# A change to a kernel

A Trainium2 kernel in raw Bass. Each change is traced through the code before it is run; then its result is given, and at the end why.

## The inputs

From the reference program:

~~~python
kernel_name = 'mk_hybrid_d2_jaxref_r8_55c7af'
~~~

The reference program's inputs, by name, type and shape:

~~~text
L0_attn_a_x: float32 [8, 256, 128]
L0_attn_a_W_f: float32 [384, 128]
L0_attn_a_b_f: float32 [384]
L0_attn_a_W_down: float32 [128, 192]
L0_attn_b_Wqkv: float32 [384, 128]
L0_attn_b_bqkv: float32 [384]
L0_attn_b_Wproj: float32 [128, 128]
L0_attn_b_bproj: float32 [128]
L0_attn_b_focal_alpha: float32 [1]
L0_attn_b_focal_gamma: float32 [1]
L0_ffn_wqkv: float32 [24, 128]
L0_ffn_w1: float32 [8, 704, 128]
L0_ffn_w2: float32 [8, 128, 352]
L1_attn_a_norm_weight: float32 [128]
L1_attn_a_w_qkv: float32 [384, 128]
L1_attn_a_temperature: float32 [8, 1, 1]
L1_attn_a_w_out: float32 [128, 128]
L1_attn_b_Wq: float32 [128, 1024]
L1_attn_b_Wkv: float32 [128, 2048]
L1_attn_b_Wo: float32 [1024, 128]
L1_attn_b_bo: float32 [128]
L1_attn_b_rel_emb: float32 [32, 16]
L1_ffn_ln_w: float32 [128]
L1_ffn_ln_b: float32 [128]
L1_ffn_router_w: float32 [128, 8]
L1_ffn_gate_w: float32 [8, 128, 256]
L1_ffn_up_w: float32 [8, 128, 256]
L1_ffn_down_w: float32 [8, 256, 128]
L1_ffn_sh_gate: float32 [128, 256]
L1_ffn_sh_up: float32 [128, 256]
L1_ffn_sh_down: float32 [256, 128]
~~~

## The kernel

This version passes the check below. Parts that the changes do not touch are left out, as marked.

~~~python
from contextlib import ExitStack
import numpy as np
# ... lines 3 to 9 stand in the diff
P = 128
B, N, D = 8, 256, 128
TOKENS = B * N
TILES = TOKENS // P
TPB = N // P
CH = 512
CHUNKS = TOKENS // CH
TPC = CH // P
BPC = CH // N
HEADS = 16
TOP_E = 8
UNROLL = 4
FAR = 1e30
GRU_E = 192
GRU_H = GRU_E // 2
F0 = 352
F1 = 256
F0_BLOCKS = [(0, 128), (128, 128), (256, 96)]
# ... lines 28 to 30 left out
def mean_key_bucket():
    rel = np.arange(-N, N)
    n = -rel
    half = BUCKETS // 2
    ret = (n < 0).astype(np.int64) * half
    n = np.abs(n)
    exact = half // 2
    ratio = np.log(np.maximum(n, 1).astype(np.float32) / np.float32(exact))
    large = exact + (ratio / np.float32(np.log(128 / exact)) * np.float32(half - exact)).astype(np.int32)
    bucket = ret + np.where(n < exact, n, np.minimum(large, half - 1))
    return (bucket[None, :] == np.arange(BUCKETS)[:, None]).astype(np.float32)
# ... lines 42 to 44 left out
def route_constants():
    p = np.arange(P)
    parts = {
        "below": p[:, None] < p[None, :],
        "iota": np.tile(p, (P, 1)),
        "partition": p[:, None],
        "pair_tile": np.tile(np.arange(2 * TILES) + 1, (P, 1)),
        "of_tile": np.tile(P * np.arange(41), (P, 1)),
        "expert_from_end": np.tile(np.arange(TOP_E) - TOP_E, (P, 1)),
    }
    return np.concatenate([parts[name] for name, _ in ROUTE_PARTS], axis=1).astype(np.float32)
class Chain:
    def __init__(self, engine, sem):
        self.engine, self.sem, self.n = engine, sem, 0
    def __call__(self, instruction):
        self.n += 1
        instruction.then_inc(self.sem, 1)
        self.engine.wait_ge(self.sem, self.n)
class Core:
    def __init__(self, nc, ctx, inputs, whole=None):
        self.nc, self.ctx, self.inp = nc, ctx, inputs
# ... lines 66 to 73 left out
        self.xnT = self.sb("stream_nT", [P, TOKENS])
        self.ident = self.sb("identity", [P, P])
# ... lines 76 to 79 left out
        self.rel_table = nc.dram_tensor("rel_table", [HEADS, 2 * N], F32)
# ... lines 81 to 87 left out
        self.bank = [ctx.enter_context(nc.psum_tensor(f"bank{i}", [P, 512], F32)) for i in range(8)]
    def sb(self, name, shape, dt=F32):
        return self.ctx.enter_context(self.nc.sbuf_tensor(name, shape, dt))
    def sem(self, name):
        return self.nc.alloc_semaphore(name)
def layer_core(core, tag):
    own = Core(core.nc, ExitStack(), core.inp, core)
    own.ctx.enter_context(core.nc.cleanup_on_exit())
    own.tag = tag
    return own
def bcast(ap, axis, n):
    ap = ap.unsqueeze(axis)
    shape = list(ap.shape)
    shape[axis] = n
    return ap.to_broadcast(shape)
class Norm:
    def __init__(self, core, second=None, weight=None, bias=None):
        c = self.c = core
        self.second, self.weight, self.bias = second, weight, bias
        t = core.tag
        self.stats = c.sb(t + "stats", [P, TILES, 6])
        self.small = c.sb(t + "norm_small", [P, 8, TILES])
        self.stats_done = c.sem(t + "stats_done")
        self.step = c.sem(t + "norm_step")
        self.var_ready = c.sem(t + "var_ready")
        self.std_ready = c.sem(t + "std_ready")
        self.xn_done = c.sem(t + "xn_done")
        self.turned = c.sem(t + "turned")
        self.xnT_done = c.sem(t + "xnT_done")
        if second == "ln":
            self.keep = c.sb(t + "norm_keep", [P, 2, TILES])
            self.kept, self.x_kept = c.sem(t + "kept"), c.sem(t + "x_kept")
    def vector(self, dve):
# ... lines 121 to 127 left out
        link = Chain(dve, self.step)
# ... lines 129 to 148 left out
        for i in range(CHUNKS):
# ... lines 150 to 153 left out
            part = c.xn[:, i * TPC:(i + 1) * TPC, :]
# ... lines 155 to 169 left out
    def scalar(self, act):
        c, s = self.c, self.small
        act.wait_ge(self.var_ready, 1)
        act.activation(s[:, 3, :], s[:, 2, :], ACT.Sqrt, bias=c.eps[:, 0:1], scale=1.0 / D).then_inc(self.std_ready, 1)
        if self.second:
            eps = c.eps[:, 1:2] if self.second == "rms" else c.eps[:, 0:1]
            act.wait_ge(self.var_ready, 2)
            act.activation(s[:, 6, :], s[:, 5, :], ACT.Sqrt, bias=eps).then_inc(self.std_ready, 1)
        for i in range(CHUNKS):
            act.wait_ge(self.turned, i + 1)
            act.activation(c.xnT[:, i * CH:(i + 1) * CH], c.bank[i % 2][:, :], ACT.Copy).then_inc(self.xnT_done, 1)
    def tensor(self, pe):
        c = self.c
        for i in range(CHUNKS):
            pe.wait_ge(self.xn_done, i + 1)
            if i >= 2:
                pe.wait_ge(self.xnT_done, i - 1)
            for j in range(TPC):
                ins = pe.transpose(c.bank[i % 2][:, j * P:(j + 1) * P], c.xn[:, i * TPC + j, :], c.ident[:, :])
            ins.then_inc(self.turned, 1)
# ... lines 190 to 193 left out
        loaded, made = c.sem("x_loaded"), c.sem("consts_made")
# ... lines 195 to 199 left out
        block = c.ctx.enter_context(nc.Block())
        @block.sync
        def _(sp):
            xv = c.inp["x"].rearrange("b (t p) d -> p (b t) d", p=P)
            for i in range(CHUNKS):
                sp.dma_start(c.x[:, i * TPC:(i + 1) * TPC, :], xv[:, i * TPC:(i + 1) * TPC, :]).then_inc(loaded, 16)
            sp.dma_start(c.consts[:, :], c.inp["route_consts"]).then_inc(consts_loaded, 16)
            sp.dma_start(emb[:, :], c.inp["rel_emb"]).then_inc(emb_loaded, 16)
            sp.dma_start(onehot[:, :], c.inp["rel_onehot"]).then_inc(emb_loaded, 16)
            sp.wait_ge(table_read, 1)
            sp.dma_start(c.rel_table.ap(), table[:, :]).then_inc(table_stored, 16)
            sp.wait_ge(table_stored, 16)
            src = bass.AP(c.rel_table, 1, [[1, P], [2 * N, HEADS], [1, N + P]])
            sp.dma_start(c.rel_flip[:, :, :], src).then_inc(c.flip_loaded, 16)
            sp.wait_ge(consts_loaded, 16)
            sp.wait_ge(loaded, 16 * CHUNKS)
        @block.tensor
        def _(pe):
            pe.wait_ge(emb_loaded, 32)
            pe.matmul(c.bank[0][0:HEADS, :], emb[:, :], onehot[:, :], start=True, stop=True).then_inc(table_done, 1)
        @block.vector
        def _(dve):
            dve.wait_ge(table_done, 1)
            dve.tensor_copy(table[:, :], c.bank[0][0:HEADS, :]).then_inc(table_read, 1)
        @block.gpsimd
        def _(pool):
            pool.memset(c.ident[:, :], 0.0).then_inc(made, 1)
            pool.memset(c.ones[:, :], 1.0).then_inc(made, 1)
            pool.memset(c.eps[:, 0:1], 1e-5).then_inc(made, 1)
            pool.memset(c.eps[:, 1:2], 1e-6).then_inc(made, 1)
            pool.memset(c.flip[:, :], 0.0).then_inc(made, 1)
            pool.wait_ge(made, 5)
            pool.affine_select(out=c.flip[:, :], in_=c.flip[:, :], compare_op=ALU.not_equal, fill=1.0,
                               base=1 - P, pattern=[[1, P]], channel_multiplier=1).then_inc(made, 1)
            pool.affine_select(out=c.ident[:, :], in_=c.ident[:, :], compare_op=ALU.not_equal, fill=1.0,
                               base=0, pattern=[[-1, P]], channel_multiplier=1).then_inc(made, 1)
            pool.wait_ge(made, 7)
# ... lines 237 to 240 left out
        block = c.ctx.enter_context(c.nc.Block())
        @block.sync
        def _(sp):
            ov = out.rearrange("b (t p) d -> p (b t) d", p=P)
            for i in range(CHUNKS):
                sp.dma_start(ov[:, i * TPC:(i + 1) * TPC, :], c.x[:, i * TPC:(i + 1) * TPC, :]).then_inc(stored, 16)
            sp.wait_ge(stored, 16 * CHUNKS)
# ... lines 248 to 252 left out
        norm = Norm(c)
# ... lines 254 to 262 left out
        loaded = c.sem("gru_loaded")
# ... lines 264 to 269 left out
        block = c.ctx.enter_context(nc.Block())
# ... lines 271 to 273 left out
        def _(sp):
            sp.dma_start(wf[:, :, :], c.inp["gru_wf"]).then_inc(loaded, 16)
            sp.dma_start(wd[:, :, :], c.inp["gru_wd"]).then_inc(loaded, 16)
            sp.dma_start(bf[:, :], c.inp["gru_bf"]).then_inc(loaded, 16)
# ... lines 278 to 302 left out
        def _(act):
            norm.scalar(act)
            act.wait_ge(loaded, 48)
            act.wait_ge(negated, 1)
            for s in range(STEPS):
                h, k = s % 2, s % 2
                if s >= 2:
                    act.wait_ge(scanned, s - 1)
                act.wait_ge(kz_done, s + 1)
                act.activation(coef[:, k, :], kz(s)[0:GRU_H, :], ACT.Sigmoid, bias=nbf[:, h:h + 1],
                               scale=-1.0).then_inc(gates_done, 1)
                act.activation(zed[:, k, :], kz(s)[0:GRU_H, :], ACT.Sigmoid, bias=bf[:, h:h + 1]).then_inc(gates_done, 1)
                act.wait_ge(hx_done, s + 1)
                act.activation(sig[:, k, :], hx(s)[0:GRU_H, :], ACT.Sigmoid, bias=bf[:, 2 + h:3 + h]).then_inc(gates_done, 1)
                act.activation(rel[:, k, :], hx(s)[0:GRU_H, :], ACT.Relu, bias=bf[:, 2 + h:3 + h]).then_inc(gates_done, 1)
# ... lines 318 to 342 left out
def moe_layer(core, tag, top_k, blocks, w_router, w_up, w_down, router):
# ... lines 344 to 349 left out
    PAIRS = top_k * TILES
    SLOT_TILES = -(-(top_k * TOKENS + TOP_E * (P - 1)) // P // UNROLL) * UNROLL
    SPARE = top_k * TOKENS
    STEPS_BEFORE, STEPS_IN_LOOP = 3, (SLOT_TILES - 4) // UNROLL
    with c.ctx:
        lw = c.sb(tag + "lnw", [P, D]) if top1 else None
        lb = c.sb(tag + "lnb", [P, D]) if top1 else None
        norm = Norm(c, "ln" if top1 else None, lw[:, :] if top1 else None, lb[:, :] if top1 else None)
# ... lines 358 to 368 left out
        slot, row, col = (c.sb(tag + n, [P, PAIRS]) for n in ("slot", "slot_row", "slot_tile"))
# ... lines 370 to 377 left out
        full, pad, wrap = (c.sb(tag + n, [P, SLOT_TILES]) for n in ("full", "pad", "wrap"))
# ... lines 379 to 397 left out
        routed, d_step = c.sem(tag + "routed"), c.sem(tag + "d_step")
# ... lines 399 to 404 left out
        xg_turned, xgT_done, up_done, silu_done, mul_done, hid_turned, hidT_done, down_done, y_done = (
            c.sem(tag + n) for n in ("xg_turned", "xgT_done", "up_done", "silu_done", "mul_done", "hid_turned",
                                     "hidT_done", "down_done", "y_done"))
        back_loaded = [c.sem(tag + f"back_loaded{i}") for i in range(CHUNKS)]
        block = c.ctx.enter_context(nc.Block())
# ... lines 410 to 635 left out
        def _(dve):
# ... lines 637 to 745 left out
            for i in range(CHUNKS):
                dve.wait_ge(back_loaded[i], 16 * top_k)
                if top1:
                    if i == 0:
                        dve.wait_ge(sh_added, CHUNKS)
                    part = c.x[:, i * TPC:(i + 1) * TPC, :]
# ... lines 752 to 758 left out
def channel_layer(core):
    c = layer_core(core, "chan_")
    nc = c.nc
    with c.ctx:
        nw = c.sb("chan_nw", [P, D])
        norm = Norm(c, "rms", nw[:, :])
        wqk = c.sb("chan_wqk", [P, 2 * D])
        wv, wo = c.sb("chan_wv", [P, D]), c.sb("chan_wo", [P, D])
# ... lines 767 to 776 left out
        loaded, masked = c.sem("chan_loaded"), c.sem("chan_masked")
# ... lines 778 to 783 left out
        y_done, y_added = c.sem("chan_y_done"), c.sem("chan_y_added")
        block = c.ctx.enter_context(nc.Block())
        @block.sync
        def _(sp):
            sp.dma_start(nw[:, :], c.inp["chan_nw"].partition_broadcast(P)).then_inc(loaded, 16)
            sp.dma_start(wqk[:, :], c.inp["chan_wqk"]).then_inc(loaded, 16)
            sp.dma_start(wv[:, :], c.inp["chan_wv"]).then_inc(loaded, 16)
            sp.dma_start(wo[:, :], c.inp["chan_wo"]).then_inc(loaded, 16)
            sp.dma_start(temp[:, :], c.inp["chan_temp"]).then_inc(loaded, 16)
        @block.gpsimd
        def _(pool):
            pool.memset(mask[:, :], 0.0).then_inc(masked, 1)
            pool.wait_ge(masked, 1)
            for n, (sign, base) in enumerate(((1, 0), (-1, CHD - 1))):
                m = mask[:, :].rearrange("p (h j) -> p h j", j=CHD)
                pool.affine_select(out=m, in_=m, compare_op=ALU.is_ge, fill=-FAR, base=base,
                                   pattern=[[-sign * CHD, D // CHD], [0, CHD]], channel_multiplier=sign).then_inc(masked, 1)
                pool.wait_ge(masked, n + 2)
        @block.tensor
        def _(pe):
            norm.tensor(pe)
            pe.wait_ge(loaded, 80)
# ... lines 806 to 818 left out
            for b in range(B):
                pe.wait_ge(norm.xnT_done, b // BPC + 1)
# ... lines 821 to 839 left out
            for i in range(CHUNKS):
# ... lines 841 to 844 left out
                if i == 0:
                    pe.wait_ge(gram_read, B)
# ... lines 847 to 850 left out
                ins.then_inc(y_done, 1)
        @block.scalar
        def _(act):
            norm.scalar(act)
            for b in range(B):
# ... lines 856 to 858 left out
                src = c.bank[2 + b % 2][:, :].rearrange("p (t n) -> p t n", t=TPB)
                act.activation(qk[:, b % 2, :, :], src, ACT.Copy).then_inc(qk_read, 1)
                act.activation(sq[:, b % 2, :, :], src, ACT.Square).then_inc(qk_read, 1)
            act.wait_ge(gram_read, B)
            act.activation(gram[:, :, D:GN], gram[:, :, D:GN], ACT.Sqrt).then_inc(rooted, 1)
            act.wait_ge(loaded, 80)
            act.activation(temp[:, :], temp[:, :], ACT.Exp).then_inc(rooted, 1)
            act.wait_ge(scored, 1)
            act.activation(att[:, :, :], att[:, :, :], ACT.Exp).then_inc(exped, 1)
# ... lines 868 to 875 left out
        @block.vector
        def _(dve):
            dve.wait_ge(loaded, 80)
            norm.vector(dve)
            for b in range(B):
                dve.wait_ge(gram_done, b + 1)
                dve.tensor_copy(gram[:, b, :], c.bank[4 + b % 2][:, 0:GN]).then_inc(gram_read, 1)
            link = Chain(dve, step)
            rk, rq = gram[:, :, D:2 * D], gram[:, :, 2 * D]
            dve.wait_ge(rooted, 2)
            link(dve.tensor_scalar(gram[:, :, D:GN], gram[:, :, D:GN], 1e-12, None, ALU.max))
            link(dve.reciprocal(gram[:, :, D:GN], gram[:, :, D:GN]))
            link(dve.tensor_scalar(rq, rq, temp[:, 0:1], None, ALU.mult))
            link(dve.tensor_tensor(att[:, :, :], gram[:, :, 0:D], bcast(rq, 2, D), ALU.mult))
            link(dve.tensor_tensor(att[:, :, :], att[:, :, :], rk, ALU.mult))
            dve.wait_ge(masked, 3)
            link(dve.tensor_tensor(att[:, :, :], att[:, :, :], bcast(mask[:, :], 1, B), ALU.add))
            link(dve.tensor_reduce(m8[:, :], att[:, :, :], AX.X, ALU.max))
            dve.tensor_tensor(att[:, :, :], att[:, :, :], bcast(m8[:, :], 2, D), ALU.subtract).then_inc(scored, 1)
            dve.wait_ge(exped, 1)
            link(dve.tensor_reduce(m8[:, :], att[:, :, :], AX.X, ALU.add))
            link(dve.reciprocal(m8[:, :], m8[:, :]))
            dve.tensor_tensor(att[:, :, :], att[:, :, :], bcast(m8[:, :], 2, D), ALU.mult).then_inc(att_done, 1)
            for i in range(CHUNKS):
                dve.wait_ge(y_done, i + 1)
# ... lines 901 to 906 stand in the diff
    focal = kind == "foc_"
    HD = 8 if focal else 64
    PAD = 32 if focal else 64
    HPB = P // PAD
    NBLK = HEADS // HPB
    VC = HEADS * PAD
    NV = VC // CH
    SCALE = HD ** -0.5
    BUF = 4
    T_LAG, AV_LAG = 3, 4
    SLOTS = HEADS + AV_LAG
    with c.ctx:
        norm = Norm(c)
        wq, wk = c.sb(kind + "wq", [P, NBLK, P]), c.sb(kind + "wk", [P, NBLK, P])
        wv, wo = c.sb(kind + "wv", [P, VC]), c.sb(kind + "wo", [P, NBLK, D])
        bo = c.sb(kind + "bo", [1, D])
        if focal:
            bq, bk, bv = c.sb("foc_bq", [P, NBLK]), c.sb("foc_bk", [P, NBLK]), c.sb("foc_bv", [1, VC])
            alpha, gamma = c.sb("foc_alpha", [P, 1]), c.sb("foc_gamma", [P, 1])
            shift = c.sb("foc_shift", [P, BUF, TPB])
            z1, zpow, junk = c.sb("foc_z1", [P, BUF, TPB]), c.sb("foc_zpow", [P, BUF, TPB]), c.sb("foc_e1", [P, 2, N])
            t_den = c.sb("foc_den", [P, BUF, TPB])
        else:
            rel_bias = c.sb("rel_bias", [P, HEADS, N + P])
            flipped, bias_ready = c.sem("rel_flipped"), c.sem("rel_bias_ready")
            FLIPS = HEADS * (N + P) // CH
        xb = c.sb(kind + "xb", [P, N])
        qT, kT = c.sb(kind + "qT", [P, NBLK, N]), c.sb(kind + "kT", [P, NBLK, N])
        v = c.sb(kind + "v", [P, TPB, VC])
        prob = c.sb(kind + "prob", [P, BUF, TPB, N])
        probT = c.sb(kind + "probT", [P, 2, TPB, N])
        oT = c.sb(kind + "oT", [P, NBLK, N])
        nmax, z, rz = (c.sb(kind + n, [P, BUF, TPB]) for n in ("nmax", "z", "rz"))
        loaded, xb_ready, proj_done = c.sem(kind + "loaded"), c.sem(kind + "xb_ready"), c.sem(kind + "proj_done")
        q_proj, k_proj, v_proj = c.sem(kind + "q_proj"), c.sem(kind + "k_proj"), c.sem(kind + "v_proj")
        q_ready, k_ready, v_ready = c.sem(kind + "q_ready"), c.sem(kind + "k_ready"), c.sem(kind + "v_ready")
        s_done, max_done, s_read = c.sem(kind + "s_done"), c.sem(kind + "max_done"), c.sem(kind + "s_read")
# ... lines 944 to 948 left out
        av_done, o_read = c.sem(kind + "av_done"), c.sem(kind + "o_read")
        y_done, y_added = c.sem(kind + "y_done"), c.sem(kind + "y_added")
        block = c.ctx.enter_context(nc.Block())
# ... lines 952 to 954 left out
        o_bank = lambda blk: c.bank[4 + blk % 2]
# ... lines 956 to 958 left out
        def _(sp):
            names = [(wq, "wq"), (wk, "wk"), (wv, "wv"), (bo, "bo")]
            if focal:
                names += [(bq, "bq"), (bk, "bk"), (bv, "bv")]
            for tile, name in names:
                src = c.inp[kind + name]
                dst = tile[:, :] if len(tile.shape) == 2 else tile[:, :, :].rearrange("p a b -> p (a b)")
                sp.dma_start(dst, src).then_inc(loaded, 16)
            sp.dma_start(wo[:, :, :], c.inp[kind + "wo"]).then_inc(loaded, 16)
            if focal:
                sp.dma_start(alpha[:, :], c.inp["foc_alpha"].partition_broadcast(P)).then_inc(loaded, 16)
                sp.dma_start(gamma[:, :], c.inp["foc_gamma"].partition_broadcast(P)).then_inc(loaded, 16)
        @block.gpsimd
        def _(pool):
            pool.wait_ge(norm.xnT_done, CHUNKS)
            pool.wait_ge(loaded, NLOAD)
            with pool.Fori(0, B) as b:
                pool.wait_ge(proj_done, b + 1)
                pool.tensor_copy(xb[:, :], c.xnT[:, bass.ds(b * N, N)]).then_inc(xb_ready, 1)
                for h in range(HEADS):
                    k = h % BUF
                    if focal:
                        pool.wait_ge(exp_done, b * HEADS + (h + 1))
                        pool.tensor_tensor(zpow[:, k, :], z1[:, k, :], gamma[:, 0:1].to_broadcast([P, TPB]),
                                           ALU.pow).then_inc(zpow_done, 1)
                    pool.wait_ge(rz_done, b * HEADS + (h + 1))
                    pool.sem_inc(waited[1], 1)
# ... lines 986 to 992 left out
        def _(pe):
# ... lines 994 to 1001 left out
            pe.wait_ge(loaded, NLOAD)
            pe.wait_ge(norm.xnT_done, CHUNKS)
            if not focal:
                pe.wait_ge(bias_ready, FLIPS)
            pe.sem_inc(proj_done, 1)
            with pe.Fori(0, B) as b:
                pe.wait_ge(xb_ready, b + 1)
                for i in range(NBLK):
                    if i >= 2:
                        pe.wait_ge(q_ready, b * NBLK + (i - 1))
                        pe.wait_ge(k_ready, b * NBLK + (i - 1))
                    pe.matmul(c.bank[i % 2][:, 0:N], wq[:, i, :], xb[:, :], start=True, stop=True).then_inc(q_proj, 1)
                    pe.matmul(c.bank[2 + i % 2][:, 0:N], wk[:, i, :], xb[:, :], start=True, stop=True).then_inc(k_proj, 1)
                for n in range(TPB * NV):
                    t, cc = n // NV, n % NV
                    if n >= 2:
                        pe.wait_ge(v_ready, b * (TPB * NV) + (n - 1))
# ... lines 1019 to 1028 left out
                for s in range(SLOTS):
                    if s < HEADS:
                        h, blk, r = s, s // HPB, (s % HPB) * PAD
# ... lines 1032 to 1047 left out
                    if 0 <= s - AV_LAG < HEADS:
                        h = s - AV_LAG
                        blk, r = h // HPB, (h % HPB) * PAD
# ... lines 1051 to 1067 left out
        def turn_out(eng, b, h):
            eng.wait_ge(pt_done, b * HEADS + (h + 1))
            if h >= 2:
                eng.wait_ge(av_done, b * HEADS + (h - 1))
            return probT[:, h % 2, :, :], halves(pt_bank(h))
        @block.scalar
        def _(act):
# ... lines 1075 to 1081 left out
            with act.Fori(0, B) as b:
                for i in range(NBLK):
                    act.wait_ge(k_proj, b * NBLK + (i + 1))
                    src = c.bank[2 + i % 2][:, 0:N]
# ... lines 1086 to 1094 left out
                for s in range(HEADS + T_LAG):
                    if s < HEADS:
                        h, k = s, s % BUF
                        act.wait_ge(max_done, b * HEADS + (h + 1))
                        if focal:
                            for t in range(TPB):
                                act.activation(junk[:, t, :], s_bank(h)[:, t * N:(t + 1) * N], ACT.Exp,
                                               bias=nmax[:, k, t:t + 1], accum_out=z1[:, k, t:t + 1])
                            if h >= BUF:
                                act.wait_ge(pt_done, b * HEADS + (h - BUF + 1))
                            for t in range(TPB):
                                ins = act.activation(prob[:, k, t, :], s_bank(h)[:, t * N:(t + 1) * N], ACT.Exp,
                                                     bias=shift[:, k, t:t + 1], scale=gamma[:, 0:1],
                                                     accum_out=z[:, k, t:t + 1])
                            ins.then_inc(exp_done, 1)
                            act.wait_ge(exp_done, b * HEADS + (h + 1))
                            act.sem_inc(s_read, 1)
                        else:
                            for t in range(TPB):
                                ins = act.activation(prob[:, k, t, :], prob[:, k, t, :], ACT.Exp,
                                                     bias=nmax[:, k, t:t + 1], scale=-1.0,
                                                     accum_out=z[:, k, t:t + 1])
                            ins.then_inc(exp_done, 1)
                    h = s - T_LAG
                    if not focal and 0 <= h < HEADS and h % 2 == 0:
                        dst, src = turn_out(act, b, h)
                        act.activation(dst, src, ACT.Copy).then_inc(pt_read[0], 1)
        @block.vector
        def _(dve):
            norm.vector(dve)
            dve.wait_ge(loaded, NLOAD)
            if not focal:
                dve.wait_ge(bias_ready, FLIPS)
            dve.sem_inc(y_added, 1)
            with dve.Fori(0, B) as b:
                for i in range(NBLK):
                    dve.wait_ge(q_proj, b * NBLK + (i + 1))
                    src = c.bank[i % 2][:, 0:N]
# ... lines 1133 to 1137 left out
                for s in range(HEADS + AV_LAG + 1):
                    if s < HEADS:
# ... lines 1140 to 1143 left out
                        if focal:
                            dve.tensor_reduce(nmax[:, k, :], halves(s_bank(h)), AX.X, ALU.max, negate=True).then_inc(step, 1)
                            dve.wait_ge(step, b * HEADS + (h + 1))
                            dve.tensor_scalar(shift[:, k, :], nmax[:, k, :], gamma[:, 0:1], None, ALU.mult).then_inc(max_done, 1)
                        else:
                            dve.sem_inc(waited[0], 1)
# ... lines 1150 to 1154 left out
                            ins.then_inc(max_done, 1)
                            dve.wait_ge(max_done, b * HEADS + (h + 1))
                            dve.sem_inc(s_read, 1)
                    if 1 <= s <= HEADS:
                        h, k = s - 1, (s - 1) % BUF
                        dve.wait_ge(exp_done, b * HEADS + (h + 1))
                        if focal:
                            dve.tensor_scalar(t_den[:, k, :], z[:, k, :], alpha[:, 0:1], None, ALU.mult).then_inc(scaled, 1)
# ... lines 1163 to 1167 left out
                            dve.reciprocal(rz[:, k, :], rz[:, k, :]).then_inc(rz_done, 1)
                        else:
                            dve.reciprocal(rz[:, k, :], z[:, k, :]).then_inc(rz_done, 1)
                    h = s - T_LAG
                    if 0 <= h < HEADS and (focal or h % 2):
                        dst, src = turn_out(dve, b, h)
                        dve.tensor_copy(dst, src).then_inc(pt_read[h % 2], 1)
                    h = s - AV_LAG - 1
                    if 0 <= h < HEADS and h % HPB == HPB - 1:
                        i = h // HPB
                        dve.wait_ge(av_done, b * HEADS + (h + 1))
                        dve.tensor_copy(oT[:, i, :], o_bank(i)[:, 0:N]).then_inc(o_read, 1)
                dve.wait_ge(y_done, b + 1)
                part = c.x[:, bass.ds(b * TPB, TPB), :]
                dve.tensor_tensor(part, part, y_bank[:, 0:TPB * D].rearrange("p (t d) -> p t d", d=D),
# ... lines 1183 to 1185 left out
def lay_out(i):
    a = {"x": i["L0_attn_a_x"]}
    wf = i["L0_attn_a_W_f"]
    a["gru_wf"] = wf.reshape(4, GRU_H, D).transpose(2, 0, 1)
    a["gru_bf"] = i["L0_attn_a_b_f"].reshape(4, GRU_H).T
    a["gru_wd"] = i["L0_attn_a_W_down"].T.reshape(2, GRU_H, D).transpose(1, 0, 2)
    def blocks_of(w, blocks):
        out = np.zeros((w.shape[0], P, len(blocks), D), w.dtype)
        for k, (f0, fn) in enumerate(blocks):
            out[:, 0:fn, k] = w[:, f0:f0 + fn]
        return out
    a["ffn0_router"] = i["L0_ffn_wqkv"].T
    a["route_consts"] = route_constants()
    a["ffn0_up"] = i["L0_ffn_w1"].transpose(2, 0, 1)
    a["ffn0_down"] = blocks_of(i["L0_ffn_w2"].transpose(0, 2, 1), F0_BLOCKS).transpose(1, 0, 2, 3)
    a["ffn1_router"] = i["L1_ffn_router_w"]
    a["ffn1_up"] = np.concatenate([i["L1_ffn_gate_w"], i["L1_ffn_up_w"]], axis=2).transpose(1, 0, 2)
    a["ffn1_down"] = blocks_of(i["L1_ffn_down_w"], F1_BLOCKS).transpose(1, 0, 2, 3)
    a["sh_up"] = np.concatenate([i["L1_ffn_sh_gate"], i["L1_ffn_sh_up"]], axis=1)
    a["sh_down"] = blocks_of(i["L1_ffn_sh_down"][None], F1_BLOCKS)[0]
# ... lines 1206 to 1220 stand in the diff
    a["chan_wv"] = w[2 * D:]
    a["chan_wo"] = i["L1_attn_a_w_out"].T
    a["chan_nw"] = i["L1_attn_a_norm_weight"]
    a["chan_temp"] = np.repeat(i["L1_attn_a_temperature"].reshape(D // CHD, 1), CHD, axis=0)
    a["rel_wq"] = i["L1_attn_b_Wq"]
    a["rel_wk"], a["rel_wv"] = i["L1_attn_b_Wkv"][:, 0:1024], i["L1_attn_b_Wkv"][:, 1024:]
    a["rel_wo"] = i["L1_attn_b_Wo"].reshape(8, P, D).transpose(1, 0, 2)
    a["rel_bo"] = i["L1_attn_b_bo"][None]
    a["rel_emb"] = i["L1_attn_b_rel_emb"]
    a["rel_onehot"] = mean_key_bucket()
    return {k: np.ascontiguousarray(v) for k, v in a.items()}
def build_program(nc, inputs, out, layers=range(8)):
    with ExitStack() as ctx:
        core = Core(nc, ctx, inputs)
# ... lines 1235 to 1241 stand in the diff
        store_layer(core, out)
def kernel(**inputs):
    import concourse.bacc as bacc
    from concourse.bass_utils import run_bass_kernel_spmd
    nc = bacc.Bacc("TRN2", target_bir_lowering=False, num_devices=1)
    arrays = {f"in_{k}": v for k, v in lay_out({k: np.asarray(v) for k, v in inputs.items()}).items()}
    handles = {k: nc.dram_tensor(k, a.shape, mybir.dt.from_np(a.dtype), kind="ExternalInput").ap()
               for k, a in arrays.items()}
    out = nc.dram_tensor("out_dram", (B, N, D), F32, kind="ExternalOutput").ap()
    build_program(nc, {k[3:]: h for k, h in handles.items()}, out)
    result = run_bass_kernel_spmd(nc, [arrays], core_ids=[0])
    return result.results[0]["out_dram"]
~~~

## The check

Each version is built for the chip and then run in the instruction-level simulator with its race detector on. The run must end, and the outputs must be finite and agree with the reference within bounds. A version can fail by a data race, a semaphore race, a deadlock, NaN or inf, wrong values, a read of memory that it has not written, or a refusal by the build. The simulator fills memory that was never written with NaN and refuses most reads of bytes that still belong to an earlier tile.

## Change 1, to the kernel above

~~~diff
--- before.py
+++ after.py
@@ -3,7 +3,7 @@
 import concourse.bass as bass
 from concourse import mybir
 from concourse.alu_op_type import AluOpType as ALU
-F32, BF16 = mybir.dt.float32, mybir.dt.bfloat16
+F32, F32R, BF16 = mybir.dt.float32, mybir.dt.float32r, mybir.dt.bfloat16
 I32, U32 = mybir.dt.int32, mybir.dt.uint32
 ACT = mybir.ActivationFunctionType
 AX = mybir.AxisListType
@@ -901,6 +901,353 @@
                 part = c.x[:, i * TPC:(i + 1) * TPC, :]
                 dve.tensor_tensor(part, part, c.bank[4 + i % 2][:, :].rearrange("p (t d) -> p t d", d=D),
                                   ALU.add).then_inc(y_added, 1)
+class Tally:
+    def __init__(self, per_loop):
+        self.n, self.per_loop = 0, per_loop
+    def next(self, it):
+        self.n += 1
+        return it * self.per_loop + self.n
+    def leave_loop(self, iterations):
+        self.n += self.per_loop * (iterations - 1)
+def focal_layer(core):
+    c = layer_core(core, "foc_")
+    nc = c.nc
+    HD, ROWS = 8, 32
+    HPB, NBLK = P // ROWS, HEADS * ROWS // P
+    MAX_ROW = 3 * HD
+    VC = HD + 1
+    SCALE = HD ** -0.5
+    LOOPS = (B - 4) // 2
+    with c.ctx:
+        norm = Norm(c)
+        wq, wk = c.sb("foc_wq", [P, NBLK, P]), c.sb("foc_wk", [P, NBLK, P])
+        wv, wo = c.sb("foc_wv", [P, HEADS * VC]), c.sb("foc_wo", [P, D])
+        bq, bk, low = c.sb("foc_bq", [P, NBLK]), c.sb("foc_bk", [P, NBLK]), c.sb("foc_low", [P, 2])
+        bv, bo = c.sb("foc_bv", [P, HEADS * VC]), c.sb("foc_bo", [P, D])
+        alpha, gamma = c.sb("foc_alpha", [P, 1]), c.sb("foc_gamma", [P, 1])
+        xb = c.sb("foc_xb", [P, N])
+        raw = [c.sb(f"foc_raw{i}", [P, 2, N]) for i in range(2)]
+        high = [c.sb(f"foc_high{i}", [P, 2, N], F32R) for i in range(2)]
+        q1, k1 = ([c.sb(f"foc_{n}{i}", [P, NBLK, N], F32R) for i in range(2)] for n in ("q", "k"))
+        q2 = c.sb("foc_q2", [P, NBLK, N], F32R)
+        v = [c.sb(f"foc_v{i}", [P, TPB, HEADS, ROWS]) for i in range(2)]
+        nmax = c.sb("foc_nmax", [P, 2, HEADS, TPB])
+        nmax_high = c.sb("foc_nmax_high", [P, HPB, TPB], F32R)
+        nmax_wide = c.sb("foc_nmax_wide", [P, TPB, NBLK, HPB, ROWS])
+        z1, zpow = c.sb("foc_z1", [P, 2, HEADS, TPB]), c.sb("foc_zpow", [P, 2, HEADS, TPB])
+        junk = c.sb("foc_junk", [P, 2, TPB, N])
+        prob = [c.sb(f"foc_prob{i}", [P, TPB, N]) for i in range(2)]
+        oT = [c.sb(f"foc_oT{i}", [P, N]) for i in range(2)]
+        o = c.sb("foc_o", [P, TPB, HEADS, VC])
+        out, outT = c.sb("foc_out", [P, TPB, D]), c.sb("foc_outT", [P, N])
+        den, rz = c.sb("foc_den", [P, TPB, HEADS]), c.sb("foc_rz", [P, TPB, HEADS])
+        names = ("loaded", "cleared", "xbo_done", "xb_ready", "proj_done", "proj_free", "raw_ready", "high_done",
+                 "qk_ready", "v_done", "v_ready", "s1_done", "max_done", "e1_done", "zpow_ready", "d_step",
+                 "nmax_ready", "nmax_turned", "q2_ready", "s2_done", "prob_ready", "av_done", "oT_ready", "o_turned",
+                 "turn_free", "out_ready", "out_turned", "outT_ready", "y_done", "held")
+        (loaded, cleared, xbo_done, xb_ready, proj_done, proj_free, raw_ready, high_done, qk_ready, v_done, v_ready,
+         s1_done, max_done, e1_done, zpow_ready, d_step, nmax_ready, nmax_turned, q2_ready, s2_done, prob_ready,
+         av_done, oT_ready, o_turned, turn_free, out_ready, out_turned, outT_ready, y_done, held) = (
+            c.sem("foc_" + n) for n in names)
+        block = c.ctx.enter_context(nc.Block())
+        s1_bank, s2_bank = (lambda h: c.bank[h % 2]), (lambda h: c.bank[2 + h % 2])
+        o_bank, proj_bank = (lambda blk: c.bank[4 + blk % 2]), c.bank[6]
+        left, right = c.bank[7][:, 0:N], c.bank[7][:, N:2 * N]
+        LOADS = 11
+        def nth(it, n, per, i):
+            return it * (2 * per) + (n * per + i + 1)
+        def bodies(engine, body, tallies=()):
+            for b in range(-2, 1):
+                body(b, 0)
+            with engine.Fori(0, LOOPS) as it:
+                for b in range(1, 3):
+                    body(b, it)
+            for t in tallies:
+                t.leave_loop(LOOPS)
+            for b in range(1 + 2 * LOOPS, B + 1):
+                body(b, 0)
+        @block.sync
+        def _(sp):
+            for tile, name in ((wq, "wq"), (wk, "wk")):
+                sp.dma_start(tile[:, :, :].rearrange("p a b -> p (a b)"), c.inp["foc_" + name]).then_inc(loaded, 16)
+            for tile, name in ((wv, "wv"), (wo, "wo"), (bq, "bq"), (bk, "bk"), (low, "low")):
+                sp.dma_start(tile[:, :], c.inp["foc_" + name]).then_inc(loaded, 16)
+            for tile, name in ((bv, "bv"), (bo, "bo"), (alpha, "alpha"), (gamma, "gamma")):
+                sp.dma_start(tile[:, :], c.inp["foc_" + name].partition_broadcast(P)).then_inc(loaded, 16)
+        @block.tensor
+        def _(pe):
+            norm.tensor(pe)
+            pe.wait_ge(loaded, 16 * LOADS)
+            pe.wait_ge(norm.xnT_done, CHUNKS)
+            proj_uses, turn_uses = Tally(10), Tally(12)
+            def project(n, it, i):
+                pe.wait_ge(proj_free, proj_uses.next(it))
+                x = c.xnT[:, bass.ds(it * (2 * N) + n * N, N)]
+                pe.matmul(proj_bank[:, 0:N], wq[:, i, :], x, start=True, stop=True)
+                pe.matmul(proj_bank[:, N:2 * N], wk[:, i, :], x, start=True, stop=True).then_inc(proj_done, 1)
+            def project_v(n, it):
+                pe.wait_ge(proj_free, proj_uses.next(it))
+                pe.wait_ge(xb_ready, nth(it, n, 1, 0))
+                for t in range(TPB):
+                    ins = pe.matmul(proj_bank[:, t * HEADS * VC:(t + 1) * HEADS * VC], xb[:, t * P:(t + 1) * P],
+                                    wv[:, :], start=True, stop=True)
+                ins.then_inc(v_done, 1)
+            def first_scores(n, it, h):
+                blk, r = h // HPB, (h % HPB) * ROWS
+                if h % HPB == 0:
+                    pe.wait_ge(qk_ready, nth(it, n, NBLK, blk) + 2)
+                pe.wait_ge(e1_done, nth(it, n, HEADS, h))
+                for t in range(TPB):
+                    ins = pe.matmul(s1_bank(h)[:, t * N:(t + 1) * N], q1[n % 2][r:r + ROWS, blk, t * P:(t + 1) * P],
+                                    k1[n % 2][r:r + ROWS, blk, :], start=True, stop=True)
+                ins.then_inc(s1_done, 1)
+            def turn_nmax(n, it, blk):
+                pe.wait_ge(nmax_ready, nth(it, n, NBLK, blk))
+                for t in range(TPB):
+                    ins = pe.transpose(left[:, t * P:(t + 1) * P],
+                                       nmax_wide[:, t, blk, :, :].rearrange("p h r -> p (h r)"), c.ident[:, :])
+                ins.then_inc(nmax_turned, 1)
+            def second_scores(n, it, h):
+                blk, r = h // HPB, (h % HPB) * ROWS
+                if h % HPB == 0:
+                    pe.wait_ge(q2_ready, nth(it, n, NBLK, blk))
+                pe.wait_ge(prob_ready, nth(it, n, HEADS, h))
+                for t in range(TPB):
+                    ins = pe.matmul(s2_bank(h)[:, t * N:(t + 1) * N], k1[n % 2][r:r + ROWS, blk, t * P:(t + 1) * P],
+                                    q2[r:r + ROWS, blk, :], start=True, stop=True)
+                ins.then_inc(s2_done, 1)
+            def weigh(n, it, h):
+                blk, r = h // HPB, (h % HPB) * ROWS
+                if h == 0:
+                    pe.wait_ge(v_ready, nth(it, n, 1, 0))
+                if h % HPB == 0:
+                    pe.wait_ge(oT_ready, nth(it, n, NBLK, blk))
+                pe.wait_ge(prob_ready, nth(it, n, HEADS, h) + 2)
+                for t in range(TPB):
+                    ins = pe.matmul(o_bank(blk)[r:r + ROWS, 0:N], v[n % 2][:, t, h, :], prob[h % 2][:, t, :],
+                                    start=(t == 0), stop=(t == TPB - 1))
+                ins.then_inc(av_done, 1)
+            def turn_o(n, it, blk):
+                pe.wait_ge(oT_ready, nth(it, n, NBLK, blk) + 2)
+                for t in range(TPB):
+                    ins = pe.transpose(right[:, t * P:(t + 1) * P], oT[blk % 2][:, t * P:(t + 1) * P], c.ident[:, :])
+                ins.then_inc(o_turned, 1)
+            def turn_out(n, it):
+                pe.wait_ge(out_ready, nth(it, n, 1, 0))
+                pe.wait_ge(turn_free, turn_uses.next(it))
+                for t in range(TPB):
+                    ins = pe.transpose(right[:, t * P:(t + 1) * P], out[:, t, :], c.ident[:, :])
+                ins.then_inc(out_turned, 1)
+            def output(n, it):
+                pe.wait_ge(outT_ready, nth(it, n, 1, 0))
+                pe.wait_ge(turn_free, turn_uses.next(it))
+                for t in range(TPB):
+                    ins = pe.matmul(right[:, t * D:(t + 1) * D], outT[:, t * P:(t + 1) * P], wo[:, :], start=True,
+                                    stop=True)
+                ins.then_inc(y_done, 1)
+            def body(b, it):
+                last, now, ahead, far = (0 <= n < B for n in (b - 1, b, b + 1, b + 2))
+                for s in range(HEADS + 1):
+                    if ahead and s < HEADS:
+                        first_scores(b + 1, it, s)
+                    if now and s < HEADS:
+                        second_scores(b, it, s)
+                    if now and s >= 1:
+                        weigh(b, it, s - 1)
+                    if s == 2 and (now or last):
+                        pe.wait_ge(turn_free, turn_uses.next(it))
+                        if now:
+                            turn_nmax(b, it, NBLK - 1)
+                        if last:
+                            turn_o(b - 1, it, NBLK - 1)
+                    if s == 3 and ahead:
+                        project_v(b + 1, it)
+                    if s == 5 and last:
+                        turn_out(b - 1, it)
+                    if s % HPB == 2 and s > HPB and (ahead or now):
+                        blk = s // HPB - 1
+                        pe.wait_ge(turn_free, turn_uses.next(it))
+                        if ahead:
+                            turn_nmax(b + 1, it, blk)
+                        if now:
+                            turn_o(b, it, blk)
+                    if s == 8 and last:
+                        output(b - 1, it)
+                    if far and s in (5, 9, 13, 16):
+                        project(b + 2, it, (s - 2) // HPB)
+            bodies(pe, body, (proj_uses, turn_uses))
+        @block.scalar
+        def _(act):
+            norm.scalar(act)
+            act.wait_ge(loaded, 16 * LOADS)
+            act.preload_act_table(ACT.Exp)
+            def body(b, it):
+                for h in range(HEADS):
+                    if 0 <= b < B:
+                        act.wait_ge(s2_done, nth(it, b, HEADS, h))
+                        act.wait_ge(av_done, nth(it, b, HEADS, h))
+                        act.activation(prob[h % 2][:, :, :].rearrange("p t n -> p (t n)"), s2_bank(h)[:, :], ACT.Exp,
+                                       scale=gamma[:, 0:1]).then_inc(prob_ready, 1)
+                    if 0 <= b + 1 < B:
+                        par = (b + 1) % 2
+                        act.wait_ge(max_done, nth(it, b + 1, HEADS, h))
+                        act.wait_ge(e1_done, nth(it, b + 1, HEADS, h))
+                        for t in range(TPB):
+                            ins = act.activation(junk[:, h % 2, t, :], s1_bank(h)[:, t * N:(t + 1) * N], ACT.Exp,
+                                                 bias=nmax[:, par, h, t:t + 1], accum_out=z1[:, par, h, t:t + 1])
+                        ins.then_inc(e1_done, 1)
+            bodies(act, body)
+        @block.gpsimd
+        def _(pool):
+            for i in range(2):
+                pool.memset(v[i][:, :, :, :], 0.0).then_inc(cleared, 1)
+            pool.memset(nmax_wide[:, :, :, :, :], 0.0).then_inc(cleared, 1)
+            pool.wait_ge(loaded, 16 * LOADS)
+            for i in range(CHUNKS):
+                pool.wait_ge(norm.xn_done, i + 1)
+                part = c.x[:, i * TPC:(i + 1) * TPC, :]
+                pool.tensor_tensor(part, part, bcast(bo[:, :], 1, TPC), ALU.add).then_inc(xbo_done, 1)
+            pool.wait_ge(norm.xnT_done, CHUNKS)
+            def split(n, it, i):
+                pool.wait_ge(raw_ready, nth(it, n, NBLK, i))
+                pool.sem_inc(held, 1)
+                pool.wait_ge(qk_ready, nth(it, n, NBLK, i))
+                pool.sem_inc(held, 1)
+                r, hi = raw[i % 2], high[i % 2]
+                pool.tensor_copy(hi[:, :, :], r[:, :, :]).then_inc(high_done, 1)
+                pool.wait_ge(high_done, nth(it, n, NBLK, i))
+                pool.sem_inc(held, 1)
+                for which, dst in enumerate((q1, k1)):
+                    ins = pool.scalar_tensor_tensor(dst[n % 2][:, i, :], hi[:, which, :], low[:, which:which + 1],
+                                                    r[:, which, :], ALU.mult, ALU.add)
+                ins.then_inc(qk_ready, 1)
+            def body(b, it):
+                if 0 <= b + 1 < B:
+                    if b + 1 >= 1:
+                        pool.wait_ge(v_done, nth(it, b, 1, 0))
+                    pool.tensor_copy(xb[:, :], c.xnT[:, bass.ds(it * (2 * N) + (b + 1) * N, N)]).then_inc(xb_ready, 1)
+                if 0 <= b < B:
+                    pool.wait_ge(e1_done, nth(it, b, HEADS, HEADS - 1) + 2)
+                    pool.tensor_tensor(zpow[:, b % 2, :, :], z1[:, b % 2, :, :],
+                                       bcast(gamma[:, 0:1].to_broadcast([P, HEADS]), 2, TPB), ALU.pow).then_inc(zpow_ready, 1)
+                if 0 <= b + 2 < B:
+                    for i in range(NBLK):
+                        split(b + 2, it, i)
+            bodies(pool, body)
+        @block.vector
+        def _(dve):
+            norm.vector(dve)
+            dve.wait_ge(loaded, 16 * LOADS)
+            dve.wait_ge(cleared, 3)
+            for sem, free in ((e1_done, 2), (prob_ready, 2), (av_done, 2), (qk_ready, 2), (oT_ready, 2),
+                              (proj_free, 1), (turn_free, 1)):
+                dve.sem_inc(sem, free)
+            steps = Tally(2 * (2 * NBLK + 3))
+            def link(ins, it):
+                ins.then_inc(d_step, 1)
+                dve.wait_ge(d_step, steps.next(it))
+            def take_projection(n, it, i):
+                dve.wait_ge(proj_done, nth(it, n, NBLK, i))
+                dve.wait_ge(qk_ready, nth(it, n, NBLK, i))
+                r = raw[i % 2]
+                dve.tensor_scalar(r[:, 0, :], proj_bank[:, 0:N], bq[:, i:i + 1], SCALE, ALU.add, ALU.mult)
+                dve.tensor_scalar(r[:, 1, :], proj_bank[:, N:2 * N], bk[:, i:i + 1], None, ALU.add).then_inc(raw_ready, 1)
+                dve.wait_ge(raw_ready, nth(it, n, NBLK, i))
+                dve.sem_inc(proj_free, 1)
+            def maximum(n, it, h):
+                dve.wait_ge(s1_done, nth(it, n, HEADS, h))
+                dve.tensor_reduce(nmax[:, n % 2, h, :], s1_bank(h)[:, :].rearrange("p (t n) -> p t n", t=TPB), AX.X,
+                                  ALU.max, negate=True).then_inc(max_done, 1)
+            def spread_nmax(n, it, blk):
+                dve.wait_ge(max_done, nth(it, n, HEADS, (blk + 1) * HPB - 1))
+                part = nmax[:, n % 2, blk * HPB:(blk + 1) * HPB, :]
+                link(dve.tensor_copy(nmax_high[:, :, :], part), it)
+                to = lambda row: nmax_wide[:, :, blk, :, row].rearrange("p t h -> p h t")
+                dve.tensor_copy(to(MAX_ROW), nmax_high[:, :, :])
+                dve.tensor_tensor(to(MAX_ROW + 1), part, nmax_high[:, :, :], ALU.subtract).then_inc(nmax_ready, 1)
+            def add_nmax(n, it, blk):
+                dve.tensor_tensor(q2[:, blk, :], q1[n % 2][:, blk, :], left, ALU.add).then_inc(q2_ready, 1)
+            def take_v(n, it):
+                dve.wait_ge(v_done, nth(it, n, 1, 0))
+                for t in range(TPB):
+                    ins = dve.tensor_tensor(v[n % 2][:, t, :, 0:VC],
+                                            proj_bank[:, t * HEADS * VC:(t + 1) * HEADS * VC].rearrange("p (h c) -> p h c", c=VC),
+                                            bv[:, :].rearrange("p (h c) -> p h c", c=VC), ALU.add)
+                ins.then_inc(v_ready, 1)
+                dve.wait_ge(v_ready, nth(it, n, 1, 0))
+                dve.sem_inc(proj_free, 1)
+            def take_oT(n, it, blk):
+                dve.wait_ge(av_done, nth(it, n, HEADS, (blk + 1) * HPB - 1) + 2)
+                dve.tensor_copy(oT[blk % 2][:, :], o_bank(blk)[:, 0:N]).then_inc(oT_ready, 1)
+            def take_o(n, it, blk):
+                for t in range(TPB):
+                    src = right[:, t * P:(t + 1) * P].rearrange("p (h r) -> p h r", r=ROWS)[:, :, 0:VC]
+                    ins = dve.tensor_copy(o[:, t, blk * HPB:(blk + 1) * HPB, :], src)
+                link(ins, it)
+            def take_turned(it, maxima, outputs):
+                if maxima:
+                    dve.wait_ge(nmax_turned, nth(it, maxima[0], NBLK, maxima[1]))
+                if outputs:
+                    dve.wait_ge(o_turned, nth(it, outputs[0], NBLK, outputs[1]))
+                if maxima:
+                    add_nmax(maxima[0], it, maxima[1])
+                if outputs:
+                    take_o(outputs[0], it, outputs[1])
+                if maxima:
+                    dve.wait_ge(q2_ready, nth(it, maxima[0], NBLK, maxima[1]))
+                dve.sem_inc(turn_free, 1)
+            def normalise(n, it):
+                link(dve.tensor_scalar(den[:, :, :], o[:, :, :, HD], alpha[:, 0:1], None, ALU.mult), it)
+                dve.wait_ge(zpow_ready, nth(it, n, 1, 0))
+                link(dve.scalar_tensor_tensor(den[:, :, :], zpow[:, n % 2, :, :].rearrange("p h t -> p t h"), 1e-6,
+                                              den[:, :, :], ALU.mult, ALU.add), it)
+                link(dve.reciprocal(rz[:, :, :], den[:, :, :]), it)
+                dve.scalar_tensor_tensor(out[:, :, :].rearrange("p t (h d) -> p (t h) d", d=HD),
+                                         o[:, :, :, 0:HD].rearrange("p t h d -> p (t h) d"), alpha[:, 0:1],
+                                         bcast(rz[:, :, :].rearrange("p t h -> p (t h)"), 2, HD), ALU.mult,
+                                         ALU.mult).then_inc(out_ready, 1)
+            def take_outT(n, it):
+                dve.wait_ge(out_turned, nth(it, n, 1, 0))
+                dve.tensor_copy(outT[:, :], right).then_inc(outT_ready, 1)
+                dve.wait_ge(outT_ready, nth(it, n, 1, 0))
+                dve.sem_inc(turn_free, 1)
+            def add_output(n, it):
+                dve.wait_ge(y_done, nth(it, n, 1, 0))
+                if n == 0:
+                    dve.wait_ge(xbo_done, CHUNKS)
+                part = c.x[:, bass.ds(it * (2 * TPB) + n * TPB, TPB), :]
+                dve.tensor_tensor(part, part, right.rearrange("p (t d) -> p t d", d=D), ALU.add).then_inc(turn_free, 1)
+            def body(b, it):
+                last, now, ahead, far = (0 <= n < B for n in (b - 1, b, b + 1, b + 2))
+                for s in range(HEADS + 1):
+                    if ahead and s < HEADS:
+                        maximum(b + 1, it, s)
+                    if s == 0 and now:
+                        spread_nmax(b, it, NBLK - 1)
+                    if s == 1 and last:
+                        take_oT(b - 1, it, NBLK - 1)
+                    if s == 3 and (now or last):
+                        take_turned(it, (b, NBLK - 1) if now else None, (b - 1, NBLK - 1) if last else None)
+                    if s == 4 and last:
+                        normalise(b - 1, it)
+                    if s == 4 and ahead:
+                        take_v(b + 1, it)
+                    if s == 6 and last:
+                        take_outT(b - 1, it)
+                    if s % HPB == 1 and s > HPB:
+                        blk = s // HPB - 1
+                        if ahead:
+                            spread_nmax(b + 1, it, blk)
+                        if now:
+                            take_oT(b, it, blk)
+                    if s % HPB == 3 and s > HPB and (ahead or now):
+                        blk = s // HPB - 1
+                        take_turned(it, (b + 1, blk) if ahead else None, (b, blk) if now else None)
+                    if s == 9 and last:
+                        add_output(b - 1, it)
+                    if far and s in (6, 10, 14, 16):
+                        take_projection(b + 2, it, (6, 10, 14, 16).index(s))
+            bodies(dve, body, (steps,))
 def attn_layer(core, kind):
     c = layer_core(core, kind)
     nc = c.nc
@@ -1206,15 +1553,21 @@
     a["ffn_ln_w"], a["ffn_ln_b"] = i["L1_ffn_ln_w"], i["L1_ffn_ln_b"]
     wq, wk, wv = i["L0_attn_b_Wqkv"].reshape(3, HEADS, 8, D)
     bq, bk, bv = i["L0_attn_b_bqkv"].reshape(3, HEADS, 8)
-    def pad(w):
-        out = np.zeros((HEADS, 32) + w.shape[2:], w.dtype)
-        out[:, 0:8] = w
+    def stacked(w):
+        out = np.zeros((HEADS, 4, 8) + w.shape[2:], w.dtype)
+        out[:, 0:3] = w[:, None]
         return out.reshape((HEADS * 32,) + w.shape[2:])
-    a["foc_wq"], a["foc_wk"], a["foc_wv"] = pad(wq).T, pad(wk).T, pad(wv).T
-    a["foc_bq"], a["foc_bk"] = pad(bq).reshape(4, P).T, pad(bk).reshape(4, P).T
-    a["foc_bv"] = pad(bv)[None]
-    a["foc_wo"] = pad(i["L0_attn_b_Wproj"].T.reshape(HEADS, 8, D)).reshape(4, P, D).transpose(1, 0, 2)
-    a["foc_bo"] = i["L0_attn_b_bproj"][None]
+    def with_sum(w, last):
+        return np.concatenate([w, np.full((HEADS, 1) + w.shape[2:], last, w.dtype)], axis=1).reshape((HEADS * 9,) + w.shape[2:])
+    a["foc_wq"], a["foc_wk"], a["foc_wv"] = stacked(wq).T, stacked(wk).T, with_sum(wv, 0).T
+    bk = stacked(bk).reshape(HEADS, 32)
+    bk[:, 24:26] = 1
+    a["foc_bq"], a["foc_bk"] = stacked(bq).reshape(4, P).T, bk.reshape(4, P).T
+    a["foc_bv"] = with_sum(bv, 1)
+    part = np.arange(P) % 32 // 8
+    a["foc_low"] = -np.stack([part == 1, part == 2], axis=1).astype(np.float32)
+    a["foc_wo"] = i["L0_attn_b_Wproj"].T
+    a["foc_bo"] = i["L0_attn_b_bproj"]
     a["foc_alpha"], a["foc_gamma"] = i["L0_attn_b_focal_alpha"], i["L0_attn_b_focal_gamma"]
     w = i["L1_attn_a_w_qkv"]
     a["chan_wqk"] = w[0:2 * D].T
@@ -1235,7 +1588,7 @@
         load_layer(core)
         moe0 = lambda tag: moe_layer(core, tag, 2, F0_BLOCKS, inputs["ffn0_router"], inputs["ffn0_up"], inputs["ffn0_down"], "attention")
         moe1 = lambda tag: moe_layer(core, tag, 1, F1_BLOCKS, inputs["ffn1_router"], inputs["ffn1_up"], inputs["ffn1_down"], "top1")
-        steps = [lambda: gru_layer(core), lambda: moe0("moe0_"), lambda: attn_layer(core, "foc_"), lambda: moe0("moe1_"),
+        steps = [lambda: gru_layer(core), lambda: moe0("moe0_"), lambda: focal_layer(core), lambda: moe0("moe1_"),
                  lambda: channel_layer(core), lambda: moe1("moe2_"), lambda: attn_layer(core, "rel_"), lambda: moe1("moe3_")]
         for n in layers:
             steps[n]()
~~~

### Trace

1. The diff, in order.
 - Adds `F32R`.
 - Adds `Tally` and `focal_layer`: semaphores `foc_*`; banks 0/1 (first scores), 2/3 (second scores), 4/5 (output), 6 (projections), 7 split into `left` and `right`. `bodies` runs b = -2..0, a two-trip loop over b = 1, 2, then b = 5..8.
 - `lay_out`: `stacked`, `with_sum`, new `foc_bk`, `foc_bv`, `foc_low`, `foc_wo`, `foc_bo`.
 - `build_program`: step 2 calls `focal_layer`.

2. Layouts. `stacked(wq).T` is [128, 512], matching `wq` flattened 4*128. `with_sum(wv, 0).T` is [128, 144], and `HEADS * VC` = 144. `with_sum(bv, 1)` is [144]. `foc_bk` is [16, 32] reshaped to (4, 128).T. Loads: 2 + 5 + 4 = 11 = `LOADS`. Every new tile read from DRAM has a load.

3. Arithmetic of the split. `low` is -1 on part 1 for q and on part 2 for k. So q1 = [hi, lo, hi, 0] and k1 = [hi, hi, lo, (1,1,0..)]. The product gives hi·hi + lo·hi + hi·lo. Rows 24 and 25 of k are 1 (zero weight, bias 1), and q1 is 0 there, so first scores are unaffected. `add_nmax` places the high and low parts of -max on rows 24 and 25 (`MAX_ROW` = 24). Second scores are therefore s - max, transposed to [key, query], and `scale=gamma` gives exp(gamma(s - max)). Column 8 of v is zero weight plus bias 1, so `o[..., HD]` is the row sum. The denominator is alpha*sum + 1e-6*z1^gamma, and the numerator is scaled by alpha. Consistent.

4. Loop counts. `nth(it, n, per, i)` is `it*2*per + n*per + i + 1`; at it = 1, n = 2 this means b = 4. Parities survive a step of two, and far reaches 4 + 2 = 6 < 8. Tallies per body: projections 4 + 1 = 5 (10 per loop); turns at s = 2, 5, 6, 8, 10, 14 = 6 (12); links 4 spreads + 4 `take_o` + 3 = 11 (22 = `2 * (2 * NBLK + 3)`). `leave_loop(2)` adds one more loop's count. On entry turn uses are 0 + 3 + 4 = 7, and the vector side frees 3 + 4 plus the initial 1. All agree.

5. Can the seven pre-incremented semaphores race with increments on other engines? Scalar raises `e1_done` only after `max_done`, which vector raises after `dve.sem_inc(sem, free)`. Scalar raises `prob_ready` after `s2_done`, whose producer waits `prob_ready >= 1`, which the initial 2 alone can supply at that moment. Pool raises `qk_ready` after `raw_ready`. PE raises `av_done` after `prob_ready >= 3`. Each later increment is behind the initial one.

6. Deadlock, middle body b. PE s=2 waits `nmax_ready` (vector s=0) and `oT_ready` (s=1). PE s=3 needs `xb`, copied after pool's split of b+1, whose last raw part vector made at s=16 of the previous body. Turn order: PE 2, 5, 6, 8, 10, 14 against vector 3, 6, 7, 9, 11, 15. PE s=5 waits `out_ready` from vector s=4, whose `maximum` needs only PE s=4. PE s=8 waits `outT_ready` and the s=7 free. PE s=9 weighs head 8 and needs block 0 read at vector s=5, after head 3 was weighed at PE s=4. Projections: PE 5, 9, 13, 16 freed by vector 6, 10, 14, 16. Body -2 starts on `proj_free` 1, and body 8 does only `last` work on both sides. No cycle found.

7. Does split(b+2) overwrite `k1[b % 2]` still read by second scores of b? `project(b+2, 0)` is issued at s=5, after heads 0..3. Block 1 is at s=9, after heads 4..7; block 2 at s=13; block 3 at s=16, after head 15. The Trainium skill's TensorE page has MATMULs start and complete in program order, so `proj_done`, then `raw_ready`, reach pool after those reads. `add_nmax(b, 3)` reads `q1` at vector s=3, earlier still.

8. `q2` has one copy. `add_nmax(b+1, 0)` follows `nmax_turned`, from a PE transpose at s=6, after heads 0..3 of b. Blocks 1 and 2 follow at s=10 and 14, block 3 in the next body. The write is behind the reads.

9. `z1` parity: scalar overwrites `z1` for b+2 after `max_done(b+2, 0)`, hence after `qk_ready` of split(b+2), which pool issues after the `zpow` of b. Each Pool core finishes its own earlier share before the later instruction, so the chain holds. `zpow` for b+2 waits for the last `e1_done` of b+2, which follows vector s=15 of body b+1; normalise(b) ran at s=4 with links. `junk`, `raw`, `high`, `prob` all wait on the k-2 count, since free is 2 and the wait is k+1.

10. PSUM. Bank 7: vector waits both `nmax_turned` and `o_turned` before reading either half, and frees once. With outputs, `take_o` is linked; with maxima, `q2_ready` is awaited before `sem_inc(turn_free, 1)`. Bank 6: `raw_ready` or `v_ready` is awaited before freeing. Banks 0/1: scalar reads after `max_done`, PE rewrites after `e1_done`. Banks 4/5: 32-row groups, `start=(t == 0)`, each in its own quadrant. Left and right `start=True` writes accumulate nothing across the bank.

11. Never-written reads. `v` rows 9..31 and the rest of `nmax_wide` are cleared; `cleared` 3 is awaited by vector, and PE follows through `v_ready` and `nmax_ready`. `oT` covers all 128 partitions. `o` receives four blocks before normalise.

12. `c.x` gets `bo` from pool after `xn_done` per chunk; `add_output` at n = 0 waits `xbo_done` 4. The normaliser's exact read lines are left out, but `xn_done` marks a finished chunk.

13. Legality. Matmul operands on `F32R` are both `F32R` tiles, written with that dtype. `add_nmax` has one PSUM input; pool touches only SBUF. All vector pairs start at partition 0. Moving `xnT` uses a loop offset. `scalar_tensor_tensor` on pool, and `preload_act_table`, are forms the Trainium skill does not rule on; no printed line contradicts them. New SBUF is about 57 KiB, mostly replacing the old layer's tiles.

14. Forecast: no fault was followed to a failure. The riskiest new access is split(b+2) into `k1[b % 2]`, closed by `if far and s in (5, 9, 13, 16): project(...)` with `pool.wait_ge(raw_ready, ...)`. Remaining doubt is builder acceptance of pool's split instruction or the `F32R` mix. A pass is expected.

Verdict before the run: it passes the check (chance of passing: 76 in 100).

### Result

The version was refused by the build.

~~~text
ValueError: I-4229: Engine Pool is invalid for TensorScalarPtr instruction. Must be DVE. A scalar_tensor_tensor runs only on the Vector engine (DVE), and the compiler refuses the program. Use nc.vector.scalar_tensor_tensor
  line 1136, in _: bodies(pool, body)
  line 961, in bodies: body(b, 0)
  line 1135, in body: split(b + 2, it, i)
  line 1121, in split: ins = pool.scalar_tensor_tensor(dst[n % 2][:, i, :], hi[:, which, :], low[:, which:which + 1],
~~~

## Trying a fix

The message refuses a `scalar_tensor_tensor` issued on Pool; that fused form runs only on the Vector engine. The refused call is in `split`, added by the change: `pool.scalar_tensor_tensor(dst[n % 2][:, i, :], hi[:, which, :], low[:, which:which + 1], ...)`, reached at the first build of `body(b, 0)`. Steps 13 and 14 only doubted this form. It computes `hi * low + r`. A repair can supply that value on Pool with two-tensor operations, which the kernel already issues there with broadcast operands, and must then order the product before the adds. Scaling `hi` in place needs no new tile, since `low` holds only 0 and -1. Moving the operation to Vector would disturb its schedule and the hand-off of `raw`. No other printed Pool line uses the fused form.

~~~diff
--- before.py
+++ after.py
@@ -1116,9 +1116,11 @@
                 r, hi = raw[i % 2], high[i % 2]
                 pool.tensor_copy(hi[:, :, :], r[:, :, :]).then_inc(high_done, 1)
-                pool.wait_ge(high_done, nth(it, n, NBLK, i))
+                pool.wait_ge(high_done, nth(it, n, 2 * NBLK, 2 * i))
+                pool.sem_inc(held, 1)
+                pool.tensor_tensor(hi[:, :, :], hi[:, :, :], bcast(low[:, :], 2, N), ALU.mult).then_inc(high_done, 1)
+                pool.wait_ge(high_done, nth(it, n, 2 * NBLK, 2 * i + 1))
                 pool.sem_inc(held, 1)
                 for which, dst in enumerate((q1, k1)):
-                    ins = pool.scalar_tensor_tensor(dst[n % 2][:, i, :], hi[:, which, :], low[:, which:which + 1],
-                                                    r[:, which, :], ALU.mult, ALU.add)
+                    ins = pool.tensor_tensor(dst[n % 2][:, i, :], hi[:, which, :], r[:, which, :], ALU.add)
                 ins.then_inc(qk_ready, 1)
             def body(b, it):
~~~

Both replacements are two-tensor operations, so the refused form is gone. `high_done` now rises twice per split, and its two waits count 2i + 1 and 2i + 2 within a batch, with 2 * NBLK per batch; only `split` uses it. Scaling by 0 or -1 is exact, so the high and low parts keep their values. The remaining risk is the mix of `F32R` and `F32` on Pool, or a later refusal or race in `focal_layer` that this error hid. A pass is somewhat more likely than not. Chance of passing: 66 in 100.

The patched version passed the check.

The run confirms that the refusal is gone and that the rest of `focal_layer` builds and passes. The patch cures the fault for the check; the patched version was not run on a chip. `split` keeps the change's arithmetic on Pool. It gives up the fused form: each `split` issues one more Pool compute instruction, one more wait, on the doubled `high_done` count, and one more `pool.sem_inc(held, 1)`. The patch is a single hunk, and its parts were not run apart. A repair did not have to stay on Pool: the message itself proposes `nc.vector.scalar_tensor_tensor`, and that move was not run.

## Why change 1 failed

The deciding rule comes from the build's message: Pool may not issue the fused scalar-and-two-tensor form, whatever its operands and waits. Before the change no printed Pool line used it; the printed compute calls there were `memset`, `affine_select`, `tensor_copy` and `tensor_tensor`, and the patch stays within those. The run showed no second fault.

On a chip. The build refuses this version, so no program exists and nothing reaches a chip.

The trace in hindsight. Step 13 went wrong. It listed `scalar_tensor_tensor` on pool among forms that "no printed line contradicts", and so let the absence of a rule stand for legality. The printed code gave a warning: the printed parts of the passing kernel offered no example of the fused form on Pool, though other parts are left out. The Trainium skill, on the Vector engine, lists `scalar_tensor_tensor` among the instructions whose SBUF inputs the compiler back end compares. The evidence called for a lower chance than the 76 in 100 that was given. Step 14 did name "pool's split instruction" as a remaining doubt; its other doubt, the `F32R` mix, did not stop the patched version.

The counts of step 4 recount correctly. Step 13's "about 57 KiB" is low: the tiles that `focal_layer` itself allocates come to about 61 KiB per partition, which plays no part in the refusal.

To carry over. When a change gives an engine an operation that the passing kernel never issues there, check that this engine accepts that instruction form; a `scalar_tensor_tensor` runs only on the Vector engine, while on Pool separate `tensor_tensor` calls, a multiply and then an add, passed here.
